# A change to a kernel

A Trainium2 kernel in Tile for eight cores. Each change is traced through the code before it is run; then its result is given, and at the end why.

## The inputs

From the reference program:

~~~python
kernel_name = 'mk_decoder_preln_d1_seqx_r4_9e4102'
~~~

The reference program's inputs, by name, type and shape, before any split over the cores:

~~~text
x: bfloat16 [4, 512, 512]
ctx_2048: bfloat16 [4, 512, 512]
L0_attn_W_qkv: bfloat16 [8192, 512]
L0_attn_W_z: bfloat16 [4096, 512]
L0_attn_W_b: bfloat16 [32, 512]
L0_attn_W_a: bfloat16 [32, 512]
L0_attn_conv_w: bfloat16 [8192, 1, 4]
L0_attn_dt_bias: bfloat16 [32]
L0_attn_A_log: bfloat16 [32]
L0_attn_norm_w: bfloat16 [128]
L0_attn_W_out: bfloat16 [512, 4096]
L0_ffn_w1: bfloat16 [2048, 512]
L0_ffn_w2: bfloat16 [512, 2048]
~~~

## The kernel

This version passes the check below.

~~~python
import concourse.bass as bass
from concourse import mybir
F32 = mybir.dt.float32
BF = mybir.dt.bfloat16
F16 = mybir.dt.float16
I32 = mybir.dt.int32
ET = mybir.EngineType
AF = mybir.ActivationFunctionType
ALU = mybir.AluOpType
AX = mybir.AxisListType
PSUM = bass.MemoryType.PSUM
DRAM = bass.MemoryType.DRAM
GRP = [list(range(8))]
def input_shard_spec():
    bt = ("core_a", "core_b")
    al = ("core_a", "core_b", "hbm")
    return {
        "x": (bt, None, None),
        "ctx_2048": (bt, None, None),
        "L0_attn_W_z": ("hbm", None),
        "L0_attn_W_b": ("hbm", None),
        "L0_attn_W_a": ("hbm", None),
        "L0_attn_dt_bias": ("hbm",),
        "L0_attn_A_log": ("hbm",),
        "L0_attn_W_out": (None, "hbm"),
        "L0_ffn_w1": (al, None),
        "L0_ffn_w2": (al, None),
    }
DBG = None
def dump(nc, name, ap):
    if DBG is not None and name in DBG:
        nc.sync.dma_start(out=DBG[name][:], in_=ap)
def bc(ap, axis, n):
    u = ap.unsqueeze(axis)
    sh = list(u.shape)
    sh[axis] = n
    return u.broadcast_to(sh)
def kernel(tc, ins, outs):
    nc = tc.nc
    x, ctx = ins["x"], ins["ctx_2048"]
    Wqkv, Wz = ins["L0_attn_W_qkv"], ins["L0_attn_W_z"]
    cw = ins["L0_attn_conv_w"]
    Wo = ins["L0_attn_W_out"]
    out = outs[0]
    V, A, P, G, S = nc.vector, nc.scalar, nc.tensor, nc.gpsimd, nc.sync
    from contextlib import ExitStack
    with ExitStack() as st:
        cst = st.enter_context(tc.tile_pool(name="cst", bufs=1))
        fx = st.enter_context(tc.tile_pool(name="fx", bufs=1))
        ov = st.enter_context(tc.tile_pool(name="ov", bufs=1))
        ps_pool = st.enter_context(tc.tile_pool(name="ps", bufs=8, space=PSUM))
        dr = st.enter_context(tc.tile_pool(name="dr", bufs=1, space=DRAM))
        def ps(shape, dt=F32):
            return ps_pool.tile(shape, dt, tag="ps", name="ps")
        sp = S.partition_id()
        shalf = sp % 2
        spart = S.snap((sp // 2) * 2 + (1 - shalf))
        vp = V.partition_id()
        vhalf = vp % 2
        voff = [V.snap(vhalf * 64), V.snap(64 - vhalf * 64)]
        vpart = V.snap((vp // 2) * 2 + (1 - vhalf))
        xt = ov.tile([128, 4, 512], BF, name="xt", offset=0)
        for i in range(4):
            S.dma_start(out=xt[:, i, :], in_=x[0, i * 128:(i + 1) * 128, :])
        wabT = ov.tile([128, 4, 32], BF, name="wabT", offset=7168)
        S.dma_start_transpose(out=wabT[:, :, 0:16], in_=ins["L0_attn_W_a"][:, :])
        S.dma_start_transpose(out=wabT[:, :, 16:32], in_=ins["L0_attn_W_b"][:, :])
        def wpiece(src):
            t = ov.tile([128, 4, 512], BF, name="wst", tag="wst", bufs=4, offset=7680)
            S.dma_start_transpose(out=t[:], in_=src)
            return t
        wsrc = [Wqkv[bass.ds(shalf * 1024 + 2048 + i * 512, 512), :] for i in range(2)]
        wsrc += [Wqkv[bass.ds(shalf * 1024 + i * 512, 512), :] for i in range(2)]
        wsrc += [Wqkv[bass.ds(shalf * 2048 + 4096 + i * 512, 512), :] for i in range(4)]
        wsrc += [Wz[i * 512:(i + 1) * 512, :] for i in range(4)]
        pieces = {}
        def need(i):
            if i < 12 and i not in pieces:
                pieces[i] = wpiece(wsrc[i])
        vecs = cst.tile([1, 32], BF, name="vecs")
        S.dma_start(out=vecs[:, 0:16], in_=ins["L0_attn_dt_bias"][:].unsqueeze(0))
        S.dma_start(out=vecs[:, 16:32], in_=ins["L0_attn_A_log"][:].unsqueeze(0))
        cwn = ov.tile([32, 512], BF, name="cwn", offset=6144)
        cwf = cw[:, :, :].rearrange("(r c) o k -> r (c o k)", c=128)
        S.dma_start(out=cwn[0:8, :], in_=cwf[bass.ds(shalf * 8, 8), :])
        S.dma_start(out=cwn[8:16, :], in_=cwf[bass.ds(shalf * 8 + 16, 8), :])
        S.dma_start(out=cwn[16:32, :], in_=cwf[bass.ds(shalf * 16 + 32, 16), :])
        need(0)
        nwc = cst.tile([128, 1], BF, name="nwc")
        S.dma_start(out=nwc[:], in_=ins["L0_attn_norm_w"][:].unsqueeze(1))
        need(1)
        w1, w2 = ins["L0_ffn_w1"], ins["L0_ffn_w2"]
        w1n = ov.tile([128, 2, 512], BF, name="w1n", offset=83712)
        S.dma_start(out=w1n[:], in_=w1[:, :].rearrange("(a p) f -> p a f", p=128))
        w2n = ov.tile([64, 2048], BF, name="w2n", offset=85760)
        S.dma_start(out=w2n[:], in_=w2[:, :])
        need(2)
        need(3)
        WoT = fx.tile([128, 16, 512], BF, name="WoT")
        S.dma_start_transpose(out=WoT[:], in_=Wo[:, :])
        ident = cst.tile([128, 128], BF, name="ident")
        G.memset(ident[:], 0.0)
        G.affine_select(out=ident[:], in_=ident[:], compare_op=ALU.not_equal, fill=1.0, base=0,
                        pattern=[[-1, 128]], channel_multiplier=1)
        nhalf = cst.tile([128, 4], F32, name="nhalf")
        G.memset(nhalf[:], -0.5)
        istk = cst.tile([128, 64], BF, name="istk")
        G.memset(istk[:], 0.0)
        for j in range(2):
            G.affine_select(out=istk[:], in_=istk[:], compare_op=ALU.not_equal, fill=1.0, base=-64 * j,
                            pattern=[[-1, 64]], channel_multiplier=1)
        istk2 = cst.tile([128, 64], BF, name="istk2")
        G.tensor_scalar(istk2[:], istk[:], 2.0, None, op0=ALU.mult)
        u128 = cst.tile([128, 128], F32, name="u128")
        G.memset(u128[:], 1.0)
        G.affine_select(out=u128[:], in_=u128[:], compare_op=ALU.is_ge, fill=0.0, base=0,
                        pattern=[[1, 128]], channel_multiplier=-1)
        onesf = cst.tile([128, 128], F32, name="onesf")
        G.memset(onesf[:], 1.0)
        strict = cst.tile([128, 128], BF, name="strict")
        G.memset(strict[:], 1.0)
        G.affine_select(out=strict[:], in_=strict[:], compare_op=ALU.is_gt, fill=0.0, base=0,
                        pattern=[[1, 128]], channel_multiplier=-1)
        low = cst.tile([128, 128], BF, name="low")
        G.memset(low[:], 0.0)
        G.affine_select(out=low[:], in_=low[:], compare_op=ALU.is_ge, fill=-30000.0, base=0,
                        pattern=[[1, 128]], channel_multiplier=-1)
        sel = cst.tile([80, 16], BF, name="sel")
        G.memset(sel[:], 0.0)
        for m in range(3):
            G.affine_select(out=sel[:], in_=sel[:], compare_op=ALU.not_equal, fill=1.0, base=-32 * m,
                            pattern=[[-1, 16]], channel_multiplier=1)
        ones = cst.tile([128, 128], BF, name="ones")
        G.memset(ones[:], 1.0)
        small = st.enter_context(tc.tile_pool(name="small", bufs=4))
        def ln_stats(src_list, n):
            mv = small.tile([128, 4, 2], F32, name="mv")
            for i, s_ in enumerate(src_list):
                bs = small.tile([128, V.BN_STATS_DIM], F32, name="bs")
                V.bn_stats(bs[:], s_)
                V.bn_aggr(mv[:, i, :], bs[:])
            ve = small.tile([128, 4], F32, name="ve")
            V.tensor_scalar(ve[:, 0:n], mv[:, 0:n, 1], 1e-5, None, op0=ALU.add)
            rs = small.tile([128, 4], F32, name="rs")
            G.tensor_tensor(rs[:, 0:n], ve[:, 0:n], nhalf[:, 0:n], op=ALU.pow)
            return mv, rs
        def rsqrt_steps(dst, src, np_, n, pool, its):
            xh = pool.tile([128, n], F32, name="rqx", bufs=1)
            t = pool.tile([128, n], F32, name="rqt", bufs=1)
            V.tensor_scalar(dst.bitcast(I32), src.bitcast(I32), -0.5, 1597463007.0, op0=ALU.mult, op1=ALU.add)
            V.tensor_scalar(xh[0:np_, :], src, -0.5, None, op0=ALU.mult)
            for _ in range(its):
                V.tensor_tensor(t[0:np_, :], dst, dst, op=ALU.mult)
                V.tensor_tensor(t[0:np_, :], t[0:np_, :], xh[0:np_, :], op=ALU.mult)
                yield
                V.scalar_tensor_tensor(dst, t[0:np_, :], 1.5, dst, op0=ALU.add, op1=ALU.mult)
            yield
        hT = ov.tile([128, 4, 512], BF, name="hT", offset=24064)
        mv, rs = ln_stats([xt[:, i, :] for i in range(4)], 4)
        for i in range(4):
            xn = ov.tile([128, 512], BF, name="xn", tag="xn", bufs=2, offset=4096)
            V.tensor_scalar(xn[:], xt[:, i, :], mv[:, i, 0:1], rs[:, i:i + 1], op0=ALU.subtract, op1=ALU.mult)
            pt = ps([128, 4, 128], BF)
            for k in range(4):
                P.transpose(pt[:, k, :], xn[:, k * 128:(k + 1) * 128], ident[:])
            A.activation(hT[:, :, i * 128:(i + 1) * 128], pt[:], AF.Copy)
        pcw = ps([128, 4, 32], BF)
        for k in range(4):
            P.transpose(pcw[:, k, :], cwn[:, k::4], ident[0:32, 0:32])
        wcol = cst.tile([128, 4, 32], BF, name="wcol")
        V.tensor_copy(wcol[:], pcw[:])
        g = cst.tile([128, 64], F32, name="g")
        lnb = cst.tile([128, 64], F32, name="lnb")
        Gc = cst.tile([128, 2, 64], F32, name="Gc")
        ghl = cst.tile([80, 512], BF, name="ghl")
        G.memset(ghl[:], 0.0)
        eg = cst.tile([128, 64], F32, name="eg")
        egc = cst.tile([128, 64], F32, name="egc")
        gsl = cst.tile([128, 64], F32, name="gsl")
        ksl = cst.tile([128, 64], F32, name="ksl")
        kse = cst.tile([128, 64], F32, name="kse")
        Db = fx.tile([128, 4, 16, 128], BF, name="Db")
        dtm = ov.tile([128, 2, 4, 4, 128], F32, name="dtm", offset=98304)
        def gates():
            pab = ps([128, 4, 32])
            for tt in range(4):
                for k in range(4):
                    P.matmul(pab[:, tt, :], lhsT=hT[:, k, tt * 128:(tt + 1) * 128], rhs=wabT[:, k, :],
                             start=(k == 0), stop=(k == 3))
            pvec = ps([128, 32])
            P.matmul(pvec[:], lhsT=ones[0:1, :], rhs=vecs[:], start=True, stop=True)
            vbc = cst.tile([128, 32], F32, name="vbc")
            V.tensor_copy(vbc[:, 0:16], pvec[:, 0:16])
            A.activation(vbc[:, 16:32], pvec[:, 16:32], AF.Exp)
            gx = ov.tile([128, 4, 32], F32, name="gx", offset=93952)
            V.tensor_tensor(gx[:, :, 0:16], pab[:, :, 0:16], bc(vbc[:, 0:16], 1, 4), op=ALU.add)
            V.tensor_scalar(gx[:, :, 16:32], pab[:, :, 16:32], -1.0, None, op0=ALU.mult)
            ga = ov.tile([128, 4, 32], F32, name="ga", offset=94464)
            V.scalar_tensor_tensor(ga[:], gx[:], -1.0, gx[:], op0=ALU.mult, op1=ALU.max)
            A.activation(ga[:], ga[:], AF.Exp, scale=-1.0)
            A.activation(ga[:], ga[:], AF.Ln, bias=1.0)
            yield
            spl = ov.tile([128, 4, 32], F32, name="spl", offset=94976)
            V.scalar_tensor_tensor(spl[:], gx[:], 0.0, ga[:], op0=ALU.max, op1=ALU.add)
            V.scalar_tensor_tensor(g[:].rearrange("p (a h) -> p a h", a=4), spl[:, :, 0:16], -1.0,
                                   bc(vbc[:, 16:32], 1, 4), op0=ALU.mult, op1=ALU.mult)
            V.tensor_scalar(lnb[:].rearrange("p (a h) -> p a h", a=4), spl[:, :, 16:32], -1.0, None, op0=ALU.mult)
            yield
            yield
            pGT = ps([16, 512])
            for tt in range(4):
                P.matmul(pGT[:, tt * 128:(tt + 1) * 128], lhsT=g[:, tt * 16:(tt + 1) * 16], rhs=u128[:],
                         start=True, stop=True)
            pG = ps([128, 2, 64])
            for i, m in enumerate([u128[:], onesf[:]]):
                P.matmul(pG[:, i, :], lhsT=m, rhs=g[:], start=True, stop=True)
            gt32 = ov.tile([16, 512], F32, name="gt32", offset=78592)
            V.tensor_copy(gt32[:], pGT[:])
            V.tensor_copy(ghl[0:16, :], gt32[:])
            gr1 = ov.tile([16, 512], F32, name="gr1", offset=80640)
            V.tensor_tensor(gr1[:], gt32[:], ghl[0:16, :], op=ALU.subtract)
            gm16 = ov.tile([16, 512], BF, name="gm16", offset=82688)
            V.tensor_copy(gm16[:], gr1[:])
            V.tensor_copy(ghl[32:48, :], gm16[:])
            V.tensor_tensor(ghl[64:80, :], gr1[:], gm16[:], op=ALU.subtract)
            V.tensor_copy(Gc[:], pG[:])
            yield
            yield
            V.tensor_tensor(gsl[:], Gc[:, 0, :], lnb[:], op=ALU.subtract)
            V.tensor_tensor(ksl[:], Gc[:, 1, :], gsl[:], op=ALU.subtract)
        def decay(tt):
            for q in range(4):
                pd = ps([128, 4, 128])
                P.matmul(pd[:], lhsT=ident[:], rhs=bc(low[:], 1, 4), start=True, stop=False)
                for hi in range(4):
                    h = q * 4 + hi
                    P.matmul(pd[:, hi, :], lhsT=sel[:, h:h + 1].broadcast_to([80, 128]),
                             rhs=ghl[:, tt * 128:tt * 128 + 128], start=False, stop=(hi == 3))
                c0 = tt * 16 + q * 4
                V.tensor_tensor(dtm[:, tt % 2, q, :, :], pd[:], bc(gsl[:, c0:c0 + 4], 2, 128), op=ALU.subtract)
                yield
        def decay_exps(pr_):
            for t_ in (2 * pr_, 2 * pr_ + 1):
                for hf in range(2):
                    A.activation(Db[:, t_, hf * 8:hf * 8 + 8, :].rearrange("p (a h) t -> p a h t", a=2),
                                 dtm[:, t_ % 2, 2 * hf:2 * hf + 2, :, :], AF.Exp)
        def gate_exps():
            A.activation(eg[:], Gc[:, 0, :], AF.Exp)
            A.activation(egc[:], Gc[:, 1, :], AF.Exp)
            A.activation(kse[:], ksl[:], AF.Exp)
        pay = ov.tile([128, 2048], BF, name="pay", offset=38912)
        pdr = dr.tile([128, 2048], BF, name="pdr")
        wdr = dr.tile([8, 128, 2048], BF, name="wdr")
        def quant(src, np_, n, sc, aoff, toff):
            sm = small.tile([128, 1], F32, name="qsm")
            V.tensor_reduce(sm[0:np_, :], src, axis=AX.X, op=ALU.add, apply_absolute_value=True)
            V.tensor_scalar(sc, sm[0:np_, :], 1.0 / n, 1e-5, op0=ALU.mult, op1=ALU.max)
            th = small.tile([128, 2], F32, name="qth")
            V.tensor_scalar(th[0:np_, 0:1], sc, 0.5, None, op0=ALU.mult)
            V.tensor_scalar(th[0:np_, 1:2], sc, -0.5, None, op0=ALU.mult)
            a = ov.tile([128, n], BF, name="qa%d" % aoff, offset=aoff)
            V.tensor_scalar(a[0:np_, :], src, th[0:np_, 1:2], None, op0=ALU.is_lt)
            t = ov.tile([128, n], BF, name="qt%d" % toff, offset=toff)
            V.scalar_tensor_tensor(t[0:np_, :], src, th[0:np_, 0:1], a[0:np_, :], op0=ALU.is_gt, op1=ALU.subtract)
            V.tensor_scalar(t[0:np_, :], t[0:np_, :], sc, None, op0=ALU.mult)
            return t
        def wquant():
            for a_ in range(2):
                sc = small.tile([128, 1], F32, name="wsc")
                t = quant(w1n[:, a_, :], 128, 512, sc[:], 89856 + a_ * 2048, 90880 + a_ * 2048)
                yield
                yield
                pt = ps([128, 4, 128], BF)
                for k in range(4):
                    P.transpose(pt[:, k, :], t[:, k * 128:(k + 1) * 128], ident[:])
                A.activation(pay[:, 0:1024].rearrange("p (k c) -> p k c", k=4)[:, :, a_ * 128:(a_ + 1) * 128], pt[:], AF.Copy)
                yield
            sc2 = small.tile([128, 1], F32, name="wsc2")
            t2 = quant(w2n[:, :], 64, 2048, sc2[0:64, :], 93952, 89856)
            yield
            yield
            yield
            for kg in range(4):
                pt = ps([128, 4, 64], BF)
                for kk in range(4):
                    k = kg * 4 + kk
                    P.transpose(pt[:, kk, :], t2[0:64, k * 128:(k + 1) * 128], ident[0:64, 0:64])
                A.activation(pay[:, 1024 + kg * 256:1024 + (kg + 1) * 256].rearrange("p (k c) -> p k c", k=4), pt[:], AF.Copy)
                yield
            S.dma_start(out=pdr[:], in_=pay[:])
            V.tensor_scalar(WoT[:].rearrange("p a b -> p (a b)"), WoT[:].rearrange("p a b -> p (a b)"), nwc[:], None,
                            op0=ALU.mult)
        kq = fx.tile([128, 8, 4, 256], BF, name="kq")
        vtok = fx.tile([128, 4, 16, 128], BF, name="vtok")
        def kk(j, tt):
            return kq[:, j, tt, 0:128]
        def qq(j, tt):
            return kq[:, j, tt, 128:256]
        kqp = [None, None]
        def pre_units(i, c, ct, res, dve_dg):
            w = pieces[i]
            pp = ps([128, 512])
            for k in range(4):
                P.matmul(pp[:], lhsT=w[:, k, c * 128:(c + 1) * 128], rhs=hT[:, k, :], start=(k == 0), stop=(k == 3))
            pre = ov.tile([128, 516], BF, name="pre", tag="pre", bufs=4, offset=28160)
            G.memset(pre[:, 0:4], 0.0)
            A.activation(pre[:, 4:516], pp[:], AF.Copy)
            dg = ov.tile([128, 4, 128], BF, name="dg", tag="dg", bufs=4, offset=34816)
            (V if dve_dg else G).tensor_tensor(dg[:], bc(ident[:], 1, 4), bc(wcol[:, :, ct], 2, 128), op=ALU.mult)
            res.append((pre, dg))
            yield
        def conv_qk(pre, dg, j, isk, sqs):
            pc = ps([128, 512])
            for k in range(4):
                P.matmul(pc[:], lhsT=dg[:, k, :], rhs=pre[:, k + 1:k + 513], start=(k == 0), stop=(k == 3))
            dst = kq[:, j, :, 0:128] if isk else kq[:, j, :, 128:256]
            A.activation(dst, pc[:].rearrange("p (a b) -> p a b", a=4), AF.Silu)
            sq = ov.tile([128, 4, 128], BF, name="sq", tag="sq", bufs=2, offset=32768)
            G.tensor_tensor(sq[:], dst, dst, op=ALU.mult)
            sqs.append((sq, j, isk))
            yield
        def norm_qk(sq, j, isk):
            sqf = sq[:].rearrange("p a b -> p (a b)")
            for tt in range(4):
                P.matmul(kqp[0 if isk else 1][:, tt, j:j + 1], lhsT=sqf[:, tt * 128:(tt + 1) * 128], rhs=ones[:, 0:1],
                         start=True, stop=True)
        def qk_stream(isk):
            res, sqs = [], []
            for n in range(8):
                i = (0 if isk else 2) + n // 4
                need(i)
                yield from pre_units(i, n % 4, n + (8 if isk else 0), res, True)
                if n % 4 == 3:
                    need(i + 4)
                if n >= 1:
                    yield from conv_qk(*res[n - 1], n - 1, isk, sqs)
                if n >= 2:
                    norm_qk(*sqs[n - 2])
            yield from conv_qk(*res[7], 7, isk, sqs)
            norm_qk(*sqs[6])
            yield
            yield
            norm_qk(*sqs[7])
        def v_stream():
            res = []
            def conv(h):
                pre, dg = res[h]
                pc = ps([128, 4, 128])
                for tt in range(4):
                    for k in range(4):
                        s0 = tt * 128 + k + 1
                        P.matmul(pc[:, tt, :], lhsT=pre[:, s0:s0 + 128], rhs=dg[:, k, :],
                                 start=(k == 0), stop=(k == 3))
                A.activation(vtok[:, :, h, :], pc[:], AF.Silu)
                yield
            for h in range(16):
                i = 4 + h // 4
                need(i)
                yield from pre_units(i, h % 4, 16 + h, res, False)
                if h % 4 == 3:
                    need(i + 4)
                if h >= 1:
                    yield from conv(h - 1)
            yield from conv(15)
        szh = [None]
        def z_stream():
            szh[0] = ov.tile([128, 16, 512], BF, name="sz", offset=98304)
            for h in range(16):
                i = 8 + h // 4
                need(i)
                w = pieces[i]
                c = h % 4
                pp = ps([128, 512])
                for k in range(4):
                    P.matmul(pp[:], lhsT=w[:, k, c * 128:(c + 1) * 128], rhs=hT[:, k, :], start=(k == 0), stop=(k == 3))
                A.activation(szh[0][:, h, :], pp[:], AF.Silu)
                yield
        n2 = cst.tile([128, 32], F32, name="n2")
        n1 = cst.tile([128, 32], F32, name="n1")
        ka = cst.tile([128, 32], F32, name="ka")
        ks = cst.tile([128, 64], F32, name="ks")
        skn = cst.tile([128, 64], F32, name="skn")
        q2e = cst.tile([128, 32], F32, name="q2e")
        def knorms():
            k2c = cst.tile([128, 32], F32, name="k2c")
            V.tensor_scalar(k2c[:], kqp[0][:].rearrange("p a b -> p (a b)"), 1e-24, None, op0=ALU.max)
            for _ in rsqrt_steps(n1[:], k2c[:], 128, 32, cst, 3):
                pass
            V.tensor_tensor(n2[:], n1[:], n1[:], op=ALU.mult)
            V.tensor_tensor(ka[:], k2c[:], n1[:], op=ALU.mult)
        def kscales():
            def v3(t):
                return t.rearrange("p (b e) -> p b e", e=2)
            V.scalar_tensor_tensor(v3(skn[:]), v3(eg[:]), -1.0, bc(n1[:], 2, 2), op0=ALU.mult, op1=ALU.mult)
            V.tensor_tensor(v3(ks[:]), v3(kse[:]), bc(n2[:], 2, 2), op=ALU.mult)
        That = [fx.tile([128, 16, 128], BF, name="That%d" % i) for i in range(4)]
        PB = [slice(0, 64), slice(64, 128)]
        def zero_that():
            for t_ in range(4):
                G.memset(That[t_][64:128, :, 0:64], 0.0)
        def kqpart(tt):
            for jg in range(2):
                KQ = ov.tile([128, 4, 128], BF, name="KM", tag="KM", bufs=4, offset=74496)
                pk = ps([128, 4, 128])
                for jj in range(4):
                    j = jg * 4 + jj
                    P.matmul(pk[:, jj, :], lhsT=kk(j, tt), rhs=qq(j, tt), start=True, stop=True)
                c0 = tt * 8 + jg * 4
                V.tensor_tensor(KQ[:], pk[:], bc(n2[:, c0:c0 + 4], 2, 128), op=ALU.mult)
                d_ = Db[:, tt, jg * 8:jg * 8 + 8, :].rearrange("p (j e) t -> p j e t", e=2)
                V.tensor_tensor(d_, bc(KQ[:], 2, 2), d_, op=ALU.mult)
                yield
        def newton(tt, hh):
            h0 = hh * 8
            KM = ov.tile([128, 4, 128], BF, name="KM", tag="KM", bufs=4, offset=74496)
            pk = ps([128, 4, 128])
            for jj in range(4):
                j = hh * 4 + jj
                P.matmul(pk[:, jj, :], lhsT=kk(j, tt), rhs=kk(j, tt), start=True, stop=True)
            for jj in range(4):
                j = hh * 4 + jj
                V.scalar_tensor_tensor(KM[:, jj, :], pk[:, jj, :], n2[:, tt * 8 + j:tt * 8 + j + 1],
                                       strict[:], op0=ALU.mult, op1=ALU.mult)
            Ao = ov.tile([128, 8, 64], BF, name="Ao", tag="Ao", bufs=3, offset=56064)
            U12 = ov.tile([128, 8, 64], BF, name="U12", tag="U12", bufs=6, offset=47872)
            for dst, rows, c0 in ((Ao, PB[0], 0), (Ao, PB[1], 64), (U12, PB[0], 64)):
                V.tensor_tensor(dst[rows, :, :].rearrange("p (j e) t -> p j e t", e=2), bc(KM[rows, :, c0:c0 + 64], 2, 2),
                                Db[rows, tt, h0:h0 + 8, c0:c0 + 64].rearrange("p (j e) t -> p j e t", e=2), op=ALU.mult)
            R = ov.tile([128, 8, 64], BF, name="R", tag="R", bufs=6, offset=59136)
            V.tensor_tensor(R[:], bc(istk[:], 1, 8), Ao[:], op=ALU.subtract)
            yield
            pt = ps([128, 8, 64])
            for hi in range(8):
                for a in PB:
                    P.matmul(pt[a, hi, :], lhsT=Ao[a, hi, :], rhs=istk[a, :], start=True, stop=True)
            At = ov.tile([128, 8, 64], BF, name="At", tag="At", bufs=5, offset=65280)
            V.tensor_tensor(At[:], pt[:], bc(istk[:], 1, 8), op=ALU.add)
            yield
            for it in range(5):
                py = ps([128, 8, 64])
                for hi in range(8):
                    for a in PB:
                        P.matmul(py[a, hi, :], lhsT=R[a, hi, :], rhs=At[a, hi, :], start=True, stop=True)
                Z = ov.tile([128, 8, 64], BF, name="Z", tag="Z", bufs=4, offset=70400)
                V.tensor_tensor(Z[:], bc(istk2[:], 1, 8), py[:], op=ALU.subtract)
                yield
                pr = ps([128, 8, 64])
                for hi in range(8):
                    for a in PB:
                        P.matmul(pr[a, hi, :], lhsT=Z[a, hi, :], rhs=R[a, hi, :], start=True, stop=True)
                if it == 4:
                    pT = ps([128, 8, 64])
                    for hi in range(8):
                        P.matmul(pT[0:64, hi, :], lhsT=R[0:64, hi, :], rhs=Z[0:64, hi, :], start=True, stop=True)
                    RT = ov.tile([128, 8, 64], BF, name="RT", tag="RT", bufs=2, offset=54016)
                    A.activation(RT[0:64, :, :], pT[0:64, :, :], AF.Copy)
                R = ov.tile([128, 8, 64], BF, name="R", tag="R", bufs=6, offset=59136)
                A.activation(R[:], pr[:], AF.Copy)
                yield
            ka_ = bc(ka[:, tt * 8 + hh * 4:tt * 8 + hh * 4 + 4], 2, 2)
            for rows, c0 in ((PB[0], 0), (PB[1], 64)):
                G.tensor_tensor(That[tt][rows, h0:h0 + 8, c0:c0 + 64].rearrange("p (j e) t -> p j e t", e=2),
                                R[rows, :, :].rearrange("p (j e) t -> p j e t", e=2),
                                bc(ka_[rows, :, :], 3, 64), op=ALU.mult)
            pm = ps([128, 8, 64])
            for hi in range(8):
                P.matmul(pm[64:128, hi, :], lhsT=U12[0:64, hi, :], rhs=RT[0:64, hi, :], start=True, stop=True)
            M1 = U12
            A.activation(M1[64:128, :, :], pm[64:128, :, :], AF.Copy, scale=-1.0)
            yield
            px = ps([128, 8, 64])
            for hi in range(8):
                P.matmul(px[0:64, hi, :], lhsT=M1[64:128, hi, :], rhs=R[64:128, hi, :], start=True, stop=True)
            V.tensor_tensor(That[tt][0:64, h0:h0 + 8, 64:128].rearrange("p (j e) t -> p j e t", e=2),
                            px[0:64, :, :].rearrange("p (j e) t -> p j e t", e=2),
                            bc(ka_[0:64, :, :], 3, 64), op=ALU.mult)
            yield
        Kst = [None] * 4
        def prep(tt):
            Ks = ov.tile([128, 16, 128], BF, name="Ks", tag="Ks", bufs=2, offset=78592)
            Kst[tt] = Ks
            for jg in range(2):
                pk = ps([128, 4, 128])
                for jj in range(4):
                    P.matmul(pk[:, jj, :], lhsT=kk(jg * 4 + jj, tt), rhs=ident[:], start=True, stop=True)
                c0 = tt * 16 + jg * 8
                V.tensor_tensor(Ks[:, jg * 8:jg * 8 + 8, :].rearrange("p (j e) c -> p j e c", e=2),
                                bc(pk[:], 2, 2),
                                bc(ks[:, c0:c0 + 8].rearrange("p (j e) -> p j e", e=2), 3, 128), op=ALU.mult)
                yield
        def step(gen):
            try:
                next(gen)
                return True
            except StopIteration:
                return False
        def seq(*gs):
            for g_ in gs:
                yield from g_
        with tc.manual_schedule(engines={ET.PE, ET.Activation, ET.DVE, ET.Pool}):
            kqp[0] = ps([128, 4, 8])
            ga_, kk_ = seq(gates(), decay(0), decay(1)), qk_stream(True)
            step(ga_)
            step(kk_)
            step(kk_)
            zero_that()
            while True:
                a_ = step(ga_)
                b_ = step(kk_)
                b_ = step(kk_) or b_
                if not (a_ or b_):
                    break
            gate_exps()
            decay_exps(0)
            knorms()
            kscales()
            kqp[1] = ps([128, 4, 8])
            def fill_c():
                yield from qk_stream(False)
                V.tensor_scalar(q2e[:], kqp[1][:].rearrange("p a b -> p (a b)"), 1e-24, 1e-6, op0=ALU.max, op1=ALU.mult)
                yield from v_stream()
                yield from z_stream()
            def side():
                yield from decay(2)
                yield from decay(3)
                decay_exps(1)
                yield
                for t_ in (0, 1, 2):
                    while newt_done[t_] < 2:
                        yield
                    yield from kqpart(t_)
                    if t_ < 2:
                        yield from prep(t_)
                while newt_done[3] < 2:
                    yield
                yield from kqpart(3)
            fill = fill_c()
            wq = wquant()
            for _ in range(8):
                step(fill)
            chains = []
            sd = side()
            newt_done = [0] * 4
            rnd, nxt = 0, 0
            while nxt < 8 or chains:
                if nxt < 8 and rnd >= 2.7 * nxt:
                    chains.append((nxt // 2, newton(nxt // 2, nxt % 2)))
                    nxt += 1
                for ch in list(chains):
                    if not step(ch[1]):
                        chains.remove(ch)
                        newt_done[ch[0]] += 1
                for _ in range(2):
                    step(fill)
                step(sd)
                if rnd > 4:
                    step(wq)
                rnd += 1
            while True:
                a_ = step(fill)
                b_ = step(wq)
                c_ = step(sd)
                if not (a_ or b_ or c_):
                    break
        sz = szh[0]
        dump(nc, "Db", Db[:])
        with tc.collective(replica_groups=GRP, shared_outs=[wdr[:]], sems=1) as cc:
            inc = cc.remote_dma_broadcast_einops(wdr[:], pdr[:], remote_sem=cc.sems[0], repeat="R p f -> S R p f")
            cc.wait_inc(cc.sems[0], inc, acquire=[wdr[:]])
        wE = ov.tile([128, 8, 2048], BF, name="wE", offset=0)
        St = [ov.tile([128, 4, 128], BF, name="St%d" % i, offset=38912 + i * 1024) for i in range(4)]
        Sd = [ov.tile([128, 4, 128], BF, name="Sd%d" % i, offset=43008 + i * 1024) for i in range(4)]
        xnA = fx.tile([128, 512], BF, name="xnA")
        xnB = fx.tile([128, 512], BF, name="xnB")
        xns = [xnA, xnB]
        x2s = [ov.tile([128, 512], F32, name="x2_0", offset=73472), ov.tile([128, 512], F32, name="x2_1", offset=36864)]
        og = dr.tile([2, 8, 128, 512], BF, name="og")
        evd = [dr.tile([8, 64, 512], BF, name="evd%d" % i) for i in range(2)]
        x1s, cxs, vTs = [None] * 2, [None] * 2, [None] * 2
        def e_units(c, q, Es):
            E = ov.tile([128, 4, 128], BF, name="E", tag="E", bufs=6, offset=90880)
            Eq = None
            if c > 0:
                c0 = c * 16 + q * 4
                pk = ps([128, 4, 128])
                for jj in range(2):
                    P.matmul(pk[:, 2 * jj:2 * jj + 2, :], lhsT=kk(q * 2 + jj, c),
                             rhs=St[q][:, 2 * jj:2 * jj + 2, :], start=True, stop=True)
                V.tensor_tensor(E[:], pk[:], bc(skn[:, c0:c0 + 4], 2, 128), op=ALU.mult)
                Eq = ov.tile([128, 4, 128], BF, name="Eq", tag="Eq", bufs=4, offset=86784)
                pk = ps([128, 4, 128])
                for jj in range(2):
                    P.matmul(pk[:, 2 * jj:2 * jj + 2, :], lhsT=qq(q * 2 + jj, c),
                             rhs=St[q][:, 2 * jj:2 * jj + 2, :], start=True, stop=True)
                for hi in range(4):
                    A.activation(Eq[:, hi, :], pk[:, hi, :], AF.Copy, scale=eg[:, c0 + hi:c0 + hi + 1])
            Es.append((E, Eq))
        def d_units(c, q, Es):
            E = Es[q][0]
            pq = ps([128, 4, 128])
            for hi in range(4):
                h = q * 4 + hi
                P.matmul(pq[:, hi, :], lhsT=That[c][:, h, :], rhs=vtok[:, c, h, :], start=True, stop=(c == 0))
                if c > 0:
                    P.matmul(pq[:, hi, :], lhsT=That[c][:, h, :], rhs=E[:, hi, :], start=False, stop=True)
            A.activation(E[:], pq[:], AF.Copy)
        def u_units(c, q, Es):
            if c == 3:
                return
            pS = ps([128, 4, 128])
            for hi in range(4):
                P.matmul(pS[:, hi, :], lhsT=Kst[c][:, q * 4 + hi, :], rhs=Es[q][0][:, hi, :], start=True, stop=True)
            if c > 0:
                V.tensor_tensor(St[q][:], Sd[q][:], pS[:], op=ALU.add)
            else:
                V.tensor_copy(St[q][:], pS[:])
            if c < 2:
                col = (c + 1) * 16 + q * 4
                G.tensor_tensor(Sd[q][:], St[q][:], bc(egc[:, col:col + 4], 2, 128), op=ALU.mult)
        def o_units(c, q, Es):
            po = ps([128, 4, 128])
            for hi in range(4):
                h = q * 4 + hi
                P.matmul(po[:, hi, :], lhsT=Es[q][0][:, hi, :], rhs=Db[:, c, h, :], start=True, stop=(c == 0))
                if c > 0:
                    P.matmul(po[:, hi, :], lhsT=Es[q][1][:, hi, :], rhs=ident[:], start=False, stop=True)
            d = sz[:, q * 4:q * 4 + 4, c * 128:c * 128 + 128]
            V.tensor_tensor(d, po[:], d, op=ALU.mult)
        def finish_tt(tt):
            i, p_ = tt // 2, tt % 2
            own = slice(64 * p_, 64 * p_ + 64)
            oth = slice(64 - 64 * p_, 128 - 64 * p_)
            if p_ == 0:
                x1s[i] = ov.tile([128, 512], F32, name="x1", tag="x1", bufs=2, offset=69376)
            x1 = x1s[i]
            xo = ov.tile([128, 512], BF, name="xo", offset=77568)
            S.dma_start(out=xo[own, :], in_=x[0, bass.ds(shalf * 64 + 128 * tt, 64), :])
            us = vtok[:, tt, :, :]
            for q in range(4):
                A.activation(us[:, q * 4:q * 4 + 4, :], sz[:, q * 4:q * 4 + 4, tt * 128:tt * 128 + 128], AF.Square)
                yield
            prs = ps([128, 16])
            for h in range(16):
                P.matmul(prs[:, h:h + 1], lhsT=us[:, h, :], rhs=ones[:, 0:1], start=True, stop=True)
            rr = small.tile([128, 16], F32, name="rr", bufs=1)
            V.scalar_tensor_tensor(rr[:].rearrange("p (j e) -> p j e", e=2), prs[:].rearrange("p (j e) -> p j e", e=2),
                                   1.0 / 128, bc(q2e[:, tt * 8:tt * 8 + 8], 2, 2), op0=ALU.mult, op1=ALU.add)
            rp = small.tile([128, 16], F32, name="rp", bufs=1)
            yield from rsqrt_steps(rp[:], rr[:], 128, 16, small, 2)
            rt = small.tile([128, 16], BF, name="rt", bufs=1)
            V.tensor_copy(rt[:], rp[:])
            yield
            prt = ps([16, 128], BF)
            P.transpose(prt[:], rt[:], ident[:])
            rb = small.tile([16, 128], BF, name="rb", bufs=1)
            A.activation(rb[:], prt[:], AF.Copy)
            yield
            for q in range(4):
                pb = ps([128, 4, 128])
                for hi in range(4):
                    h = q * 4 + hi
                    P.matmul(pb[:, hi, :], lhsT=ident[0:16, h:h + 1].broadcast_to([16, 128]), rhs=rb[:],
                             start=True, stop=True)
                for jc in range(2):
                    c0 = tt * 128 + jc * 64
                    yv = kq[:, 2 * q:2 * q + 2, tt, :].rearrange("p j (e t) -> p j e t", e=2)
                    V.tensor_tensor(yv[:, :, :, bass.ds(voff[jc ^ p_], 64)],
                                    pb[:, :, jc * 64:jc * 64 + 64].rearrange("p (j e) t -> p j e t", e=2),
                                    sz[:, q * 4:q * 4 + 4, c0:c0 + 64].rearrange("p (j e) t -> p j e t", e=2), op=ALU.mult)
                yield
            pO = ps([128, 512])
            for h in range(16):
                P.matmul(pO[:], lhsT=kq[:, h // 2, tt, (h % 2) * 128:(h % 2) * 128 + 128], rhs=WoT[:, h, :],
                         start=(h == 0), stop=(h == 15))
                if h % 4 == 3 and h < 15:
                    yield
            snd = ov.tile([128, 512], BF, name="snd", offset=75520)
            A.activation(snd[own, :], pO[oth, :], AF.Copy)
            V.tensor_tensor(x1[own, :], pO[own, :], xo[own, :], op=ALU.add)
            yield
            ev = vtok[own, 0:2, :, :].rearrange("p a b c -> p (a b c)").rearrange("p (r f) -> p r f", r=8)
            dst = evd[p_][:] if i == 0 else ev
            with tc.collective(replica_groups=GRP, shared_outs=[dst], sems=1) as cc:
                inc = cc.remote_dma_broadcast_einops(dst, snd[own, :], remote_sem=cc.sems[0], repeat="R p f -> S R p f" if i == 0 else "R p f -> S p R f")
                cc.wait_inc(cc.sems[0], inc, acquire=[dst])
            if i == 0:
                evs = ov.tile([128, 512], BF, name="evs", offset=97024)
                S.dma_start(out=evs[own, :], in_=evd[p_][bass.ds(spart, 1), :, :].rearrange("a p f -> p (a f)"))
                recv[tt] = evs[own, :]
            else:
                recv[tt] = ev[:, bass.ds(vpart, 1), :].rearrange("p a f -> p (a f)")
            yield
        recv = [None] * 4
        waits = [8, 5, 5, 0]
        def tail_const():
            G.memset(xnA[64:128, :], 0.0)
            G.memset(xnB[0:64, :], 0.0)
        def ctx_load(tt):
            i, p_ = tt // 2, tt % 2
            own = slice(64 * p_, 64 * p_ + 64)
            row = 64 - 64 * p_
            if i == 0:
                cxs[p_] = fx.tile([128, 512], BF, name="cx%d" % p_)
                vTs[p_] = fx.tile([128, 4, 66], BF, name="vT%d" % p_)
            cx, vT = cxs[p_], vTs[p_]
            if i == 0:
                G.memset(cx[row:row + 64, :], 0.0)
                G.memset(cx[row:row + 1, :], 1.0)
            S.dma_start(out=cx[own, :], in_=ctx[0, bass.ds(shalf * 64 + 128 * tt, 64), :])
            yield
            yield
            pt = ps([128, 4, 64], BF)
            for k in range(4):
                P.transpose(pt[:, k, :], cx[own, k * 128:(k + 1) * 128], ident[own, own])
            if i == 0:
                G.memset(vT[:, :, 64:66], 1.0)
            V.tensor_copy(vT[:, :, 0:64], pt[:])
            yield
        def xattn(tt):
            i, p_ = tt // 2, tt % 2
            own = slice(64 * p_, 64 * p_ + 64)
            row = 64 - 64 * p_
            xn_ = xns[p_]
            while recv[tt] is None:
                yield
            for _ in range(waits[tt]):
                yield
            x1 = x1s[i]
            cx, vT = cxs[p_], vTs[p_]
            V.tensor_tensor(x1[own, :], x1[own, :], recv[tt], op=ALU.add)
            bs = small.tile([128, V.BN_STATS_DIM], F32, name="bs")
            mv = small.tile([128, 2], F32, name="xmv")
            V.bn_stats(bs[own, :], x1[own, :])
            V.bn_aggr(mv[own, :], bs[own, :])
            ve = small.tile([128, 1], F32, name="xve")
            V.tensor_scalar(ve[own, :], mv[own, 1:2], 1e-5, None, op0=ALU.add)
            rs = small.tile([128, 1], F32, name="xrs")
            G.tensor_tensor(rs[own, :], ve[own, :], nhalf[own, 0:1], op=ALU.pow)
            V.tensor_scalar(xn_[own, :], x1[own, :], mv[own, 0:1], rs[own, :], op0=ALU.subtract, op1=ALU.mult)
            yield
            yield
            mx = small.tile([128, 4], F32, name="mx")
            for m in range(4):
                pS = ps([128, 512])
                P.matmul(pS[:], lhsT=xn_[own, m * 128:(m + 1) * 128], rhs=cx[own, :], start=True, stop=True)
                V.reduce_max(mx[:, m:m + 1], pS[:], axis=AX.X)
                yield
            mxb = small.tile([128, 4], BF, name="mxb")
            V.tensor_scalar(mxb[:], mx[:], -1.0, None, op0=ALU.mult)
            yield
            pm = ps([128, 512], BF)
            for m in range(4):
                P.transpose(pm[row:row + 1, m * 128:(m + 1) * 128], mxb[:, m:m + 1], ident[:])
            A.activation(xn_[row:row + 1, :], pm[row:row + 1, :], AF.Copy)
            yield
            yield
            eT = ov.tile([128, 4, 512], BF, name="eT", tag="eT", bufs=2, offset=47872)
            for n in range(4):
                pS = ps([128, 512])
                P.matmul(pS[:], lhsT=cx[:, n * 128:(n + 1) * 128], rhs=xn_[:], start=True, stop=True)
                A.activation(eT[:, n, :], pS[:], AF.Exp, scale=0.125)
                yield
            pr = ps([128, 4, 128])
            for m in range(4):
                for n in range(4):
                    P.matmul(pr[:, m, 0:65], lhsT=eT[:, n, m * 128:(m + 1) * 128], rhs=vT[:, n, 0:65],
                             start=(n == 0), stop=(n == 3))
            rc = small.tile([128, 4], F32, name="rc")
            V.reciprocal(rc[:], pr[:, :, 64])
            rT = ov.tile([128, 4, 64], BF, name="rT", offset=47104)
            V.tensor_tensor(rT[:], pr[:, :, 0:64], bc(rc[:], 2, 64), op=ALU.mult)
            yield
            yield
            px = ps([128, 512])
            for m in range(4):
                P.matmul(px[own, m * 128:(m + 1) * 128], lhsT=rT[:, m, :], rhs=ident[:], start=True, stop=True)
            V.tensor_tensor(x2s[i][own, :], x1[own, :], px[own, :], op=ALU.add)
            yield
        def ffn(i):
            x2 = x2s[i]
            mv, rs = ln_stats([x2[:]], 1)
            xn3 = ov.tile([128, 512], F32, name="xn3", offset=56064)
            V.tensor_scalar(xn3[:], x2[:], mv[:, 0, 0:1], rs[:, 0:1], op0=ALU.subtract, op1=ALU.mult)
            def aq(mx_):
                sc = small.tile([128, 3], F32, name="aqs")
                V.tensor_scalar(sc[:, 0:1], mx_, 1e-5, None, op0=ALU.max)
                V.reciprocal(sc[:, 1:2], sc[:, 0:1])
                V.tensor_scalar(sc[:, 1:2], sc[:, 1:2], 127.0, None, op0=ALU.mult)
                V.tensor_scalar(sc[:, 2:3], sc[:, 0:1], 1.0 / 127.0, None, op0=ALU.mult)
                return sc
            am = small.tile([128, 1], F32, name="am")
            V.tensor_reduce(am[:], xn3[:], axis=AX.X, op=ALU.max, apply_absolute_value=True)
            sc = aq(am[:])
            xq = ov.tile([128, 512], F16, name="xq", offset=58112)
            V.tensor_scalar(xq[:], xn3[:], sc[:, 1:2], 1536.0, op0=ALU.mult, op1=ALU.add)
            xi = ov.tile([128, 512], BF, name="xi", offset=59136)
            V.tensor_scalar(xi[:], xq[:], -1536.0, 127.0, op0=ALU.add, op1=ALU.min)
            for _ in range(4):
                yield
            pt = ps([128, 4, 128], BF)
            for k in range(4):
                P.transpose(pt[:, k, :], xi[:, k * 128:(k + 1) * 128], ident[:])
            xiT = ov.tile([128, 4, 128], BF, name="xiT", offset=60160)
            A.activation(xiT[:], pt[:], AF.Copy)
            yield
            yield
            gl = ov.tile([128, 2048], BF, name="gl", offset=61184)
            gm = small.tile([128, 4], F32, name="gm")
            for n in range(4):
                ph = ps([128, 512])
                for k in range(4):
                    P.matmul(ph[:], lhsT=xiT[:, k, :], rhs=wE[:, 2 * n:2 * n + 2, k * 256:(k + 1) * 256],
                             start=(k == 0), stop=(k == 3))
                A.activation(gl[:, n * 512:(n + 1) * 512], ph[:],
                             AF.Gelu_apprx_tanh, scale=sc[:, 2:3])
                V.tensor_reduce(gm[:, n:n + 1], gl[:, n * 512:(n + 1) * 512], axis=AX.X, op=ALU.max,
                                apply_absolute_value=True)
                yield
                yield
            gmm = small.tile([128, 1], F32, name="gmm")
            V.reduce_max(gmm[:], gm[:], axis=AX.X)
            s2 = aq(gmm[:])
            giT = ov.tile([128, 16, 128], BF, name="giT", offset=32768)
            for n in range(4):
                gq = ov.tile([128, 512], F16, name="gq", tag="gq", bufs=2, offset=65280)
                V.tensor_scalar(gq[:], gl[:, n * 512:(n + 1) * 512], s2[:, 1:2], 1536.0, op0=ALU.mult, op1=ALU.add)
                gi = ov.tile([128, 512], BF, name="gi", tag="gi", bufs=2, offset=67328)
                V.tensor_scalar(gi[:], gq[:], -1536.0, 127.0, op0=ALU.add, op1=ALU.min)
                yield
                pt = ps([128, 4, 128], BF)
                for k in range(4):
                    P.transpose(pt[:, k, :], gi[:, k * 128:(k + 1) * 128], ident[:])
                A.activation(giT[:, n * 4:n * 4 + 4, :], pt[:], AF.Copy)
            yield
            pf = ps([128, 512])
            for k in range(16):
                P.matmul(pf[:], lhsT=giT[:, k, :], rhs=wE[:, :, 1024 + k * 64:1024 + (k + 1) * 64],
                         start=(k == 0), stop=(k == 15))
                if k % 4 == 3 and k < 15:
                    yield
            ob = ov.tile([128, 512], BF, name="ob", offset=76544)
            V.scalar_tensor_tensor(ob[:], pf[:], s2[:, 2:3], x2[:], op0=ALU.mult, op1=ALU.add)
            yield
            with tc.collective(replica_groups=GRP, shared_outs=[og[i]], sems=1) as cc:
                inc = cc.remote_dma_broadcast_einops(og[i], ob[:], remote_sem=cc.sems[0], repeat="R p f -> S R p f")
                cc.wait_inc(cc.sems[0], inc, acquire=[og[i]])
            for p_ in range(2):
                o = out[:, :, :].rearrange("b (t h p) f -> t b h p f", h=2, p=64)[2 * i + p_]
                S.dma_start(out=o, in_=og[i, :, 64 * p_:64 * p_ + 64, :].rearrange("(b h) p f -> b h p f", h=2))
            yield
        queue = []
        def wait_units(n):
            for _ in range(n):
                yield
        def f(n=2):
            for _ in range(n):
                for g_ in list(queue):
                    if not step(g_):
                        queue.remove(g_)
        def emit_chunk(c):
            Es = []
            e_units(c, 0, Es)
            e_units(c, 1, Es)
            f(1)
            e_units(c, 2, Es)
            d_units(c, 0, Es)
            f(1)
            e_units(c, 3, Es)
            d_units(c, 1, Es)
            u_units(c, 0, Es)
            f(1)
            d_units(c, 2, Es)
            u_units(c, 1, Es)
            o_units(c, 0, Es)
            f(1)
            d_units(c, 3, Es)
            u_units(c, 2, Es)
            o_units(c, 1, Es)
            f(2)
            u_units(c, 3, Es)
            o_units(c, 2, Es)
            f(2)
            o_units(c, 3, Es)
            f(2)
        with tc.manual_schedule(engines={ET.PE, ET.Activation, ET.DVE, ET.Pool}):
            tail_const()
            S.dma_start(out=wE[:], in_=wdr[:].rearrange("s p f -> p s f"))
            for c in range(4):
                if c == 1:
                    queue.append(finish_tt(0))
                    queue.append(seq(ctx_load(0), ctx_load(1), prep(2)))
                if c == 2:
                    queue.append(prep(3))
                    queue.append(finish_tt(1))
                    queue.append(seq(xattn(0), ctx_load(2)))
                if c == 3:
                    queue.insert(0, finish_tt(2))
                    queue.append(seq(xattn(1), ctx_load(3)))
                emit_chunk(c)
            queue.insert(0, finish_tt(3))
            queue.append(xattn(2))
            while queue:
                f(1)
            queue.append(seq(wait_units(4), xattn(3)))
            queue.append(ffn(0))
            while queue:
                f(1)
            for _ in ffn(1):
                pass
~~~

## The check

Each version is built for the chip and then run in the instruction-level simulator with its race detector on. The run must end, and the outputs must be finite and agree with the reference within bounds. A version can fail by a data race, a semaphore race, a deadlock, NaN or inf, wrong values, a read of memory that it has not written, or a refusal by the build. The simulator fills memory that was never written with NaN and refuses most reads of bytes that still belong to an earlier tile. Tile gives a tile its slot at its first write; tiles of one tag take their slots in the order in which the code first writes them, while other ready work may be reordered; a deadlock over slots is found when the kernel is built.

## Change 1, to the kernel above

~~~diff
--- before.py
+++ after.py
@@ -566,7 +566,7 @@
         dump(nc, "Db", Db[:])
         with tc.collective(replica_groups=GRP, shared_outs=[wdr[:]], sems=1) as cc:
             inc = cc.remote_dma_broadcast_einops(wdr[:], pdr[:], remote_sem=cc.sems[0], repeat="R p f -> S R p f")
-            cc.wait_inc(cc.sems[0], inc, acquire=[wdr[:]])
+            cc.wait_inc(cc.sems[0], inc, acquire=[wdr[:]], expected_ns=16000)
         wE = ov.tile([128, 8, 2048], BF, name="wE", offset=0)
         St = [ov.tile([128, 4, 128], BF, name="St%d" % i, offset=38912 + i * 1024) for i in range(4)]
         Sd = [ov.tile([128, 4, 128], BF, name="Sd%d" % i, offset=43008 + i * 1024) for i in range(4)]
@@ -682,7 +682,7 @@
             dst = evd[p_][:] if i == 0 else ev
             with tc.collective(replica_groups=GRP, shared_outs=[dst], sems=1) as cc:
                 inc = cc.remote_dma_broadcast_einops(dst, snd[own, :], remote_sem=cc.sems[0], repeat="R p f -> S R p f" if i == 0 else "R p f -> S p R f")
-                cc.wait_inc(cc.sems[0], inc, acquire=[dst])
+                cc.wait_inc(cc.sems[0], inc, acquire=[dst], expected_ns=5500)
             if i == 0:
                 evs = ov.tile([128, 512], BF, name="evs", offset=97024)
                 S.dma_start(out=evs[own, :], in_=evd[p_][bass.ds(spart, 1), :, :].rearrange("a p f -> p (a f)"))
@@ -843,7 +843,7 @@
             yield
             with tc.collective(replica_groups=GRP, shared_outs=[og[i]], sems=1) as cc:
                 inc = cc.remote_dma_broadcast_einops(og[i], ob[:], remote_sem=cc.sems[0], repeat="R p f -> S R p f")
-                cc.wait_inc(cc.sems[0], inc, acquire=[og[i]])
+                cc.wait_inc(cc.sems[0], inc, acquire=[og[i]], expected_ns=6000)
             for p_ in range(2):
                 o = out[:, :, :].rearrange("b (t h p) f -> t b h p f", h=2, p=64)[2 * i + p_]
                 S.dma_start(out=o, in_=og[i, :, 64 * p_:64 * p_ + 64, :].rearrange("(b h) p f -> b h p f", h=2))
@@ -894,16 +894,10 @@
                     queue.append(finish_tt(1))
                     queue.append(seq(xattn(0), ctx_load(2)))
                 if c == 3:
-                    queue.insert(0, finish_tt(2))
+                    fin2 = finish_tt(2)
+                    queue.insert(0, fin2)
                     queue.append(seq(xattn(1), ctx_load(3)))
                 emit_chunk(c)
-            queue.insert(0, finish_tt(3))
-            queue.append(xattn(2))
-            while queue:
-                f(1)
-            queue.append(seq(wait_units(4), xattn(3)))
-            queue.append(ffn(0))
-            while queue:
-                f(1)
-            for _ in ffn(1):
+        for g_ in [fin2, finish_tt(3)] + queue + [xattn(2), ffn(0), xattn(3), ffn(1)]:
+            for _ in g_:
                 pass
~~~

### Trace

1. Hunks in order.
- Hunk 1: `wait_inc` on the `wdr` broadcast gains `expected_ns=16000`. It touches `cc.sems[0]` and DRAM tile `wdr`.
- Hunk 2: the same keyword, 5500, in `finish_tt`. It touches `evd[p_]` or the `vtok` view `ev`.
- Hunk 3: the same keyword, 6000, in `ffn`. It touches `og[i]`.
- Hunk 4: `finish_tt(2)` is named `fin2`. The tail after chunk 3 leaves the `manual_schedule` block, and each generator is drained whole in the order `fin2`, `finish_tt(3)`, the queue, `xattn(2)`, `ffn(0)`, `xattn(3)`, `ffn(1)`. It touches tags `ps`, `x1`, `eT`, `gq`, `gi` and the `small` tags, plus `snd`, `xo`, `evs`, `rT`, `cx`, `vT` and `xn_`.

2. Do hunks 1 to 3 change a semaphore value or an acquired range? `cc.wait_inc(cc.sems[0], inc, acquire=[dst], expected_ns=5500)` keeps the same semaphore, the same `inc` and the same `acquire`. The keyword's name says a duration estimate. The printed lines do not show the builder's signature, so acceptance of the keyword cannot be traced further. Nothing printed contradicts it.

3. What does the queue hold after chunk 3? `emit_chunk` calls `f` with 1+1+1+1+2+2+2 = 10 rounds. `finish_tt` yields 4 (Square) + 3 (`rsqrt_steps`, its=2) + 1 + 1 + 4 + 3 + 1 + 1 = 18 times, and sets `recv[tt]` just before the 18th yield.
- `finish_tt(0)` starts in chunk 1, so `recv[0]` is set in chunk 2, round 8.
- `finish_tt(1)` starts in chunk 2, so `recv[1]` is set in chunk 3, round 8, and round 9 removes it.
- `finish_tt(2)` starts in chunk 3 and has done 10 of 18.

4. Can a `for _ in g_` spin for ever on `while recv[tt] is None: yield`? The queue's `xattn(0)` and `xattn(1)` have `recv[0]` and `recv[1]` set by step 3. `xattn(2)` runs after `fin2`, and `xattn(3)` after `finish_tt(3)`. No loop spins.

5. `fin2` is in the list twice, once by name and once through `queue`. The second drain meets an exhausted generator and emits nothing. `fin2` is bound at c == 3, before its use.

6. Where is `xattn(0)` when the block ends? It sees `recv[0]` in chunk 2, round 8, and yields 8 times. It resumes in chunk 3, round 6, yields twice, and has then emitted m = 0, 1, 2 of the `mx` loop by round 10. The remaining m = 3 follows `fin2` and `finish_tt(3)`. Those two use `rr`, `rp`, `rt`, `rb`, `rqx`, `rqt` in `small`, never `mx`, so the half-filled `mx` is not displaced. `xattn(1)` is still inside its 5 waits and holds no tile.

7. Single slots held across drains.
- `evs` (offset 97024): tile 0 is read by `V.tensor_tensor(x1[own, :], x1[own, :], recv[tt]...)` in chunk 3, round 6. Tile 1 is written in round 8. Both orders are unchanged, and tt = 2, 3 take the `vtok` branch, so no third `evs` exists.
- `xo`: tile 2 was loaded in `fin2`'s first trip and is read at its `x1` add. `finish_tt(3)` allocates afterwards, as `fin2` is drained first.
- `snd`: tile 3's write follows tile 2's send, and its dependency on that release points backwards in code.
- `rr`, `rp`, `rt`, `rb` with bufs=1: `fin2`'s readers are all emitted before `finish_tt(3)` writes.

8. Tag `x1`, bufs=2: `x1s[0]` is read last in `xattn(1)`, and `x1s[1]` was created by `fin2` in chunk 3. There are only two tiles, so neither waits. Tag `eT`, bufs=2: `xattn(2)`'s is the third tile and reuses `xattn(0)`'s slot, whose readers (`pr` matmuls) are earlier in code. `gq` and `gi`, bufs=2: each tile's readers precede the second tile after it.

9. Do fixed offsets overlap now that auto scheduling may move work? In bytes: `wE` 0–32768, `giT` 32768–36864, `x2_1` 36864–38912, `St` to 43008, `Sd` to 47104, `rT` 47104–47616, `eT` 47872–56064, `xn3` to 58112, `xq` to 59136, `xi` to 60160, `xiT` to 61184, `gl` to 65280, `gq` to 67328, `gi` to 69376, `x1` to 73472, `x2_0` to 75520, `snd` to 76544, `ob` to 77568, `xo` to 78592, `Ks` to 86784, `Eq` to 90880, `E` to 97024, `evs` to 98048, `sz` from 98304. These tail tiles are disjoint, so no new lifetime crossing arises.

10. Persistent buffers written in place. `ctx_load(2)` follows `xattn(0)` inside one `seq`, and `ctx_load(3)` follows `xattn(1)`. Both are drained in the queue part, before `xattn(2)` and `xattn(3)`. So `cx` and `vT` hold tt = 2, 3 data when those read them. The ones row in `cx` and the zero rows in `xn_` are not rewritten, apart from `xn_[row:row+1]`, which each `xattn` writes before the `cx[:, ...]` matmul.

11. Inputs to `ffn`: `x2s[0]` is written by `xattn(0)` (`own` 0:64) and `xattn(1)` (64:128), both earlier than `ffn(0)`. `x2s[1]` comes from `xattn(2)` and `xattn(3)`, both earlier than `ffn(1)`. No rows are left unwritten.

12. PSUM accumulation outside the manual block is the sharpest question. In `xattn`, `pr[:, m, 0:65]` has four groups in one bank, each with `start=(n == 0)`. The Trainium skill on PSUM says a `first_mm` clears the bits over the whole 2 KiB bank. If m = 1, n = 0 (needing only `eT[:, 0]`) overtook m = 0, n = 1..3, the partial sum of m = 0 would be overwritten. The automatic scheduler's stated behaviour is that a same-bank pair within one tensor is ordered, with two TensorE instructions receiving queue order. The Trainium skill on TensorE says matmuls start and complete in program order, so a group closes before the next opens. The `pO`, `ph` and `pf` groups each own a tile.

13. Could `ps` with bufs=8 deadlock? Draining one generator at a time leaves one or two live `ps` tiles. `kqp[0]` and `kqp[1]` ended in the first block. First writes of a tag follow code order, and each tile's readers lie before the ninth tile's write, so code order itself satisfies every slot wait.

14. Shared outputs: `ev` for tt = 2 is `vtok[0:64, 0:2]` and for tt = 3 `vtok[64:128, 0:2]`, which are disjoint. Local users of chunks 0 and 1 (`d_units`, `us`) are emitted earlier, and `shared_outs=[dst]` declares the range. Each `og[i]` is used once. All eight cores trace the same order, so the collectives pair up. Each `tc.collective` takes its own `sems=1`.

15. Forecast: the changed text moves emission order and adds estimates, while every producer stays before its consumer. The riskiest new access is the multi-group `pr` bank under automatic scheduling, closed by queue order among same-bank TensorE writes. The remaining doubt is unseen builder behaviour around `expected_ns` and the moved collectives. A pass is expected.

Verdict before the run: it passes the check (chance of passing: 84 in 100).

### Result

The version passed the check.

## Why change 1 passed

A near version deadlocked:

~~~text
concourse.bass_interp.DeadlockException: Deadlock detected!
Tile rb_4535 (needed by I-4536, InstActivation from kernel.py::656) is waiting for a slot of tag 'rb' (without tag= or offset=, a tile's tag is its name) of pool 'small' (bufs=1); all of that tag's slots are held by rb_4479.
Tile xo_4495 (needed by I-4496, InstDMACopy from kernel.py::637) is waiting for a slot of tag 'offset=77568 bytes=1024 bufs=1 align_bytes=32' of pool 'ov' (bufs=1); all of that tag's slots are held by xo_4272.
If the tiles on a line above must be live at the same time, raise bufs= for their tag or give some of them another tag.
[cut]
~~~

From that version to this one:

~~~diff
--- before.py
+++ after.py
@@ -895,8 +895,9 @@
                     queue.append(seq(xattn(0), ctx_load(2)))
                 if c == 3:
-                    queue.insert(0, finish_tt(2))
+                    fin2 = finish_tt(2)
+                    queue.insert(0, fin2)
                     queue.append(seq(xattn(1), ctx_load(3)))
                 emit_chunk(c)
-        for g_ in [finish_tt(3)] + queue + [xattn(2), ffn(0), xattn(3), ffn(1)]:
+        for g_ in [fin2, finish_tt(3)] + queue + [xattn(2), ffn(0), xattn(3), ffn(1)]:
             for _ in g_:
                 pass
~~~

The easiest break was the half-done `fin2`. After chunk 3 it has taken 10 of 18 steps: `rb` is written and only the `q = 0` matmuls have read it, so `q = 1..3` and the `x1` add that reads `xo` are still to come. Both tiles have one slot.

`[fin2, finish_tt(3)] + queue` emits those readers before `finish_tt(3)` writes the next `xo` and `rb`. The later `fin2` inside `queue` is exhausted and emits nothing.

The near version had `[finish_tt(3)] + queue`, so all of `finish_tt(3)` came before `fin2`'s remainder. Its message fits: `rb_4535` waits on `rb_4479`, and `xo_4495` on `xo_4272`. The loop likely closes through tag `ps`: `fin2`'s remaining `pb` tiles stand behind those of `finish_tt(3)`, which need the new `rb`. The message is cut, so that link is not shown.

The deciding rule, from the task text and the message, is that tiles of a tag take slots in code order of first write, so with bufs=1 a held tile's last readers must not depend on work behind its successor.

The original kernel stepped both generators alternately, with `fin2` 10 steps ahead. `fin2` finished reading `rb` in the third tail round, before `finish_tt(3)` wrote it in the ninth. The early `xo` load could wait, since its reader came long after `fin2`'s.

The trace in hindsight. The forecast was right. Steps 5 and 7 decided it: the second `fin2` entry is empty, and "`fin2`'s readers are all emitted before `finish_tt(3)` writes". Step 13 closes the `ps` side of the same cycle. Step 2 left acceptance of `expected_ns` to an unprinted signature; the pass settles that the build takes it. Step 14 leaned on unprinted handshake code for peers writing into `vtok`. The simulator raised nothing there, which says nothing about the chip.

To carry over. When interleaved generators are changed to be drained one after another, find where each half-run one stands and drain it before any generator that first writes the same bufs=1 tags.
